# A change to a kernel

A Trainium2 kernel in raw Bass. Each change is traced through the code before it is run; then its result is given, and at the end why.

## The inputs

From the reference program:

~~~python
kernel_name = 'mk_macaron_d1_jaxref_r4_d79e43'
~~~

The reference program's inputs, by name, type and shape:

~~~text
L0_attn_x: float32 [16, 512, 256]
L0_attn_wq: float32 [256, 256]
L0_attn_w_down: float32 [256, 128]
L0_attn_wk_up: float32 [128, 256]
L0_attn_wv_up: float32 [128, 256]
L0_attn_wo: float32 [256, 256]
L0_ffn_gate_w: float32 [64, 256]
L0_ffn_gate_b: float32 [64]
L0_ffn_w1: float32 [64, 176, 256]
L0_ffn_w2: float32 [64, 256, 176]
L0_ffn_w3: float32 [64, 176, 256]
L0_ffn_ws1: float32 [352, 256]
L0_ffn_ws2: float32 [256, 352]
L0_ffn_ws3: float32 [352, 256]
~~~

## The kernel

This version passes the check below. Parts that the changes do not touch are left out, as marked.

~~~python
import concourse.bass as bass
from concourse import mybir
from contextlib import ExitStack
F32 = mybir.dt.float32
BF16 = mybir.dt.bfloat16
I32 = mybir.dt.int32
U32 = mybir.dt.uint32
ALU = mybir.AluOpType
ACT = mybir.ActivationFunctionType
AX = mybir.AxisListType
P = 128
B, T, D = 16, 512, 256
TOK = B * T
NT = T // P
DC = D // P
E, K, CAP = 64, 6, 128
# ... lines 17 to 24 left out
H, HD = 16, 16
# ... lines 26 to 49 left out
def wait_count(eng, semaphore, count):
    if not isinstance(count, int) or count > 0:
        eng.wait_ge(semaphore, count)
# ... lines 53 to 61 left out
def open_handover(nc, ctx, tag, arrivals, layer):
    to = Handover()
    to.x_loaded, to.x_rounds = arrivals.x_loaded, layer * B // XR
# ... lines 65 to 68 left out
    to.weights_loaded = [ctx.enter_context(nc.semaphore(f"{tag}_weights_loaded{s}")) for s in range(LANES)]
# ... lines 70 to 75 left out
def route_and_share(nc, w, dram, src, acc, tag, to, odd=None):
    N = B
    with ExitStack() as ctx:
        def sb(name, shape, dt=F32):
            return ctx.enter_context(nc.sbuf_tensor(f"{tag}_{name}", shape, dt))
        def ps(name, shape, dt=F32):
            return ctx.enter_context(nc.psum_tensor(f"{tag}_{name}", shape, dt))
        def sem(name):
            return ctx.enter_context(nc.semaphore(f"{tag}_{name}"))
# ... lines 85 to 92 left out
        xnT = sb("xnT", [P, DC, T])
        logitsT = sb("logitsT", [E, T])
# ... lines 95 to 102 left out
        topf = sb("topf", [P, NT, K], BF16)
        pick = sb("pick", [P, NT, K, E], BF16)
# ... lines 105 to 109 left out
        prod = sb("prod", [P, NT, K, E], BF16)
        rank = sb("rank", [P, NT, K], BF16)
        at_slot = sb("at_slot", [P, NT, CAP, K], BF16)
        who = sb("who", [P, NT, K, 2, E], BF16)
        slot_no = sb("slot_no", [P, CAP, K], BF16)
        silu = [sb(f"silu{n}", [P, T]) for n in range(RING)]
        hidden = [sb(f"hidden{j}", [P, T]) for j in range(3)]
# ... lines 117 to 119 left out
        p_turn = ps("p_turn", [P, T])
        p_gate = ps("p_gate", [P, 2, NT, E])
        p_table = ps("p_table", [P, T])
        p_up = [[ps(f"p_up{n}{g}", [P, T]) for g in range(2)] for n in range(RING)]
# ... lines 124 to 130 left out
        turned = sem("turned")
# ... lines 132 to 153 left out
        def later(i, u, steps):
            return i + (u + steps) // XR, (u + steps) % XR
# ... lines 156 to 158 left out
        with nc.Block(no_gpsimd_drain=True) as block:
            @block.sync
            def _(sp):
# ... lines 162 to 167 left out
                def chunk(c, i, u, left):
# ... lines 169 to 177 left out
                    if odd is not None:
# ... lines 179 to 183 left out
                if odd is not None:
                    sp.wait_ge(odd_zeroed, 16 * N)
            @block.gpsimd
            def _(pool):
# ... lines 188 to 194 left out
            @block.scalar
            def _(act):
                def evacuate(c, h):
                    act.wait_ge(turned, DC * c + h + 1)
# ... lines 199 to 210 left out
                def exponents(c):
                    act.wait_ge(max_ready, c + 1)
                    for t in range(NT):
                        ins = nc.scalar.activation(expd[:, t, :], p_gate[:, 0, t, :], ACT.Exp, bias=negmax[:, t:t + 1],
# ... lines 215 to 255 left out
            @block.vector
            def _(dve):
                nc.vector.memset(earlier[:], 0.0)
                nc.vector.memset(zero[:], 0.0)
                nc.vector.tensor_scalar(slot_no[:], w.iota_slot[:].unsqueeze(2).to_broadcast([P, CAP, K]),
# ... lines 261 to 275 left out
                def slots(c):
                    wait_count(dve, table_added, c)
                    for r in range(2):
                        nc.vector.tensor_tensor(at_slot[:, 2 * r:2 * r + 2, :, :],
                                                slot_no[:].unsqueeze(1).to_broadcast([P, 2, CAP, K]),
                                                rank[:, 2 * r:2 * r + 2, :].unsqueeze(2).to_broadcast([P, 2, CAP, K]),
# ... lines 282 to 289 left out
                def chunk(c, i, u, left):
# ... lines 291 to 312 left out
                    nc.vector.tensor_copy(topf[:], topi[:, :, 0:K])
                    wait_count(dve, who_ready, c)
                    dve.drain()
                    nc.vector.tensor_tensor(pick[:].rearrange("p t k e -> p (t k) e"),
                                            expert_no[:].unsqueeze(1).to_broadcast([P, NT * K, E]),
                                            topf[:].rearrange("p t k -> p (t k)").unsqueeze(2).to_broadcast([P, NT * K, E]),
# ... lines 319 to 330 left out
                    nc.vector.tensor_tensor(prod[:], pick[:], capped[:].unsqueeze(2).to_broadcast([P, NT, K, E]), ALU.mult)
# ... lines 332 to 354 left out
            @block.tensor
            def _(pe):
                def turn(c, h):
# ... lines 358 to 362 left out
                    last.then_inc(turned, 1)
                def up(c, j):
# ... lines 365 to 368 left out
                    for g, ws in enumerate((ws1T, ws3T)):
# ... lines 370 to 379 left out
                def add_to_table(c):
                    pe.wait_ge(slots_ready, 2 * c + 2)
                    pe.wait_ge(who_ready, c + 1)
                    for t in range(NT):
                        for k in range(K):
# ... lines 385 to 431 left out
def experts(nc, w, dram, accs, tag, to, pre=None):
    with ExitStack() as ctx:
        def sb(name, shape, dt=F32):
            return ctx.enter_context(nc.sbuf_tensor(f"{tag}_{name}", shape, dt))
        def ps(name, shape, dt=F32):
            return ctx.enter_context(nc.psum_tensor(f"{tag}_{name}", shape, dt))
        def sem(name):
            return ctx.enter_context(nc.semaphore(f"{tag}_{name}"))
# ... lines 440 to 451 left out
        turned = sem("turned")
# ... lines 453 to 458 left out
        with nc.Block(no_gpsimd_drain=True) as block:
            @block.sync
            def _(sp):
                if pre:
                    load_attention(sp, w, dram, pre)
# ... lines 464 to 467 left out
            @block.gpsimd
            def _(pool):
                def gather(e, s):
                    nc.gpsimd.indirect_dma_start(
                        out=got[s][:], out_offset=None, in_=dram.rows,
# ... lines 473 to 480 left out
                for u in range(2):
                    pool.wait_ge(to.rows_stored[u], 16 * B // 2)
                for e in range(LANES):
                    gather(e, e)
                for u in range(XR):
                    pool.wait_ge(to.acc_stored[u], 16 * B // XR)
# ... lines 487 to 496 left out
            @block.scalar
            def _(act):
# ... lines 499 to 506 left out
            @block.vector
            def _(dve):
                def bring(e, q, s):
                    dve.wait_ge(turned, e + 1)
# ... lines 511 to 520 left out
                if pre:
                    set_up_attention(nc, dve, pre)
                pipeline(dve, bring, multiply, scale)
            @block.tensor
            def _(pe):
                def turn(e, q, s):
# ... lines 527 to 529 left out
                    ins.then_inc(turned, 1)
# ... lines 531 to 545 left out
def pipeline(eng, first, second, third):
    first(0, 0, 0)
    first(1, 0, 1)
    second(0, 0, 0)
    with eng.Fori(0, E // LANES - 1) as q:
        for s in range(LANES):
            first(LANES * q + s + 2, q + (s + 2) // LANES, (s + 2) % LANES)
            second(LANES * q + s + 1, q + (s + 1) // LANES, (s + 1) % LANES)
            third(LANES * q + s, q, s)
    last = E // LANES - 1
    for s in range(LANES):
        e = E - LANES + s
        if s + 2 < LANES:
            first(e + 2, last, s + 2)
        if s + 1 < LANES:
            second(e + 1, last, s + 1)
        third(e, last, s)
GROUP = 4
QUADS = H // GROUP
HP = 32
MASK = 4
ROWS = HD + MASK
PAGE = 64
SCALE = HD ** -0.5
RING_BANKS, OUT_BANKS, BUFFERS = 6, 2, 3
def score_pieces(group):
    if group == "A":
        return [(0, 3, 0, 512)]
    if group == "B":
# ... lines 575 to 592 stand in the diff
NEXT_INPUT = [(0.47, ("SUM",)), (0.60, ("STATS", 0)), (0.64, ("STATS", 1)), (0.68, ("STATS", 2)), (0.78, ("STATS", 3)),
# ... lines 594 to 604 stand in the diff
    total, done, spread = sum(SHARE[step[0]] for step in main), 0, []
    for step in main:
        spread.append((done / total, step))
        done += SHARE[step[0]]
    return steps_of(spread + list(placed))
def of_batch(b, steps):
    return [(b, step) for step in steps]
def at_places(b, placed):
    return [(at, (b, step)) for at, step in placed]
# ... lines 614 to 641 stand in the diff
    def __init__(self, banks):
        self.banks, self.n = banks, 0
    def next(self):
        bank, used = self.n % self.banks, self.n // self.banks
        self.n += 1
        return bank, used
class Prepared:
    pass
def open_attention(nc, ctx, tag):
    def sb(name, shape, dt=F32):
        return ctx.enter_context(nc.sbuf_tensor(f"{tag}_{name}", shape, dt, side="right"))
    pre = Prepared()
    pre.wq, pre.w_down = sb("wq", [P, DC, D]), sb("w_down", [P, DC, P])
    pre.wk, pre.wv = sb("wk", [P, D]), sb("wv", [P, D])
    pre.wo = sb("wo", [P, DC, D])
    pre.cos, pre.sin = sb("cos", [P, T]), sb("sin", [P, T])
    pre.qs = [sb(f"qs{u}", [P, QUADS, T]) for u in range(BUFFERS)]
    pre.ks = [sb(f"ks{u}", [P, QUADS, T]) for u in range(BUFFERS)]
    pre.v = [sb(f"v{u}", [P, NT, H, HP]) for u in range(2)]
    pre.mask_placed = ctx.enter_context(nc.semaphore(f"{tag}_mask_placed"))
    pre.weights_loaded = ctx.enter_context(nc.semaphore(f"{tag}_attention_weights_loaded"))
    return pre
def group_rows(h, first, last):
    return slice(HP * h + first, HP * h + last)
def load_attention(sp, w, dram, pre):
    for to, fro in ((pre.wq, dram.wq), (pre.w_down, dram.w_down), (pre.wk, dram.wk), (pre.wv, dram.wv),
                    (pre.wo, dram.wo), (pre.cos, dram.cos), (pre.sin, dram.sin)):
        sp.dma_start(to[:], fro).then_inc(pre.weights_loaded, 16)
    for u in range(BUFFERS):
        for h in range(GROUP):
            sp.dma_start(pre.qs[u][group_rows(h, HD, ROWS), :, :],
                         dram.mask[0:MASK, 0:T].unsqueeze(1).to_broadcast([MASK, QUADS, T])
                         ).then_inc(pre.mask_placed, 16)
            sp.dma_start(pre.ks[u][group_rows(h, HD, ROWS + 1), :, :],
                         dram.mask[0:MASK + 1, T:2 * T].unsqueeze(1).to_broadcast([MASK + 1, QUADS, T])
                         ).then_inc(pre.mask_placed, 16)
def set_up_attention(nc, dve, pre):
    for u in range(2):
        nc.vector.memset(pre.v[u][:], 0.0)
    dve.drain()
    for u in range(2):
        nc.vector.memset(pre.v[u][:, :, :, HD:HD + 1], 1.0)
def attention(nc, w, dram, src, odd, dst, tag, pre):
    with ExitStack() as ctx:
        def sb(name, shape, dt=F32):
            return ctx.enter_context(nc.sbuf_tensor(f"{tag}_{name}", shape, dt))
        def ps(name, shape, dt=F32):
            return ctx.enter_context(nc.psum_tensor(f"{tag}_{name}", shape, dt))
        def sem(name):
            return ctx.enter_context(nc.semaphore(f"{tag}_{name}"))
        wq, w_down, wk, wv, wo, cos, sin = pre.wq, pre.w_down, pre.wk, pre.wv, pre.wo, pre.cos, pre.sin
        qs, ks, v = pre.qs, pre.ks, pre.v
# ... lines 694 to 697 left out
        xnT = sb("xnT", [P, DC, T])
        latT = sb("latT", [P, T])
        wait_here = sb("wait_here", [P, 1])
        swapped = [sb(f"swapped{n}", [P, T]) for n in range(2)]
        qk = [sb(f"qk{r}", [P, T]) for r in range(4)]
        probs = [sb(f"probs{n}", [P, T]) for n in range(3 * GROUP)]
        outT = [sb(f"outT{n}", [P, T]) for n in range(OUT_BANKS)]
        rsum = sb("rsum", [P, NT, 4])
        attn = sb("attn", [P, NT, D])
        attnT = sb("attnT", [P, DC, T])
        smax = sb("smax", [P, NT, H])
        smaxT = [sb(f"smaxT{n}", [H // 2, T]) for n in range(2)]
        p_ring = [ps(f"p_ring{n}", [P, T]) for n in range(RING_BANKS)]
        p_out = [ps(f"p_out{n}", [P, T]) for n in range(OUT_BANKS)]
        p_score = p_misc = p_ring
        pairs_ready = sem("pairs_ready")
        x_loaded, x_summed, x_stored = sem("x_loaded"), sem("x_summed"), sem("x_stored")
        residual_loaded = sem("residual_loaded")
        stats_ready, scales_ready, xn_ready = sem("stats_ready"), sem("scales_ready"), sem("xn_ready")
        rope_ready = sem("rope_ready")
        stack_loaded = [sem(f"stack_loaded{e}") for e in range(2)]
        bank_ready = [sem(f"bank_ready{n}") for n in range(RING_BANKS)]
        bank_free = [sem(f"bank_free{n}") for n in range(RING_BANKS)]
        misc_ready = score_ready = bank_ready
        misc_free = score_free = bank_free
        smax_loaded = [sem(f"smax_loaded{e}") for e in range(2)]
        quad_done, outT_ready = sem("quad_done"), sem("outT_ready")
        result_stored = [sem(f"result_stored{n}") for n in range(2)]
        def maxima(step, b):
# ... lines 727 to 734 stand in the diff
            misc = scores = Rotation(RING_BANKS)
            for b, steps in TURNS:
                turn(b, b % 2, steps, misc, scores)
        with nc.Block(no_gpsimd_drain=True) as block:
            @block.sync
            def _(sp):
                def load_x(n):
                    sp.dma_start(x[:], src[n]).then_inc(x_loaded, 16)
                    sp.dma_start(x_odd[:], odd[n]).then_inc(x_loaded, 16)
                def store_x(n):
                    sp.wait_ge(x_summed, n + 1)
                    sp.dma_start(src[n], x[:]).then_inc(x_stored, 16)
                load_x(0)
                store_x(0)
                sp.wait_ge(x_stored, 16)
                sp.dma_start(residual[0][:], src[0]).then_inc(residual_loaded, 16)
                last_scores = {}
                def stack(r, j):
                    e, to = r // 2, (qs if r in Q_TILES else ks)[j % BUFFERS]
                    if (j - BUFFERS, e) in last_scores:
                        bank, used = last_scores[j - BUFFERS, e]
                        sp.wait_ge(score_ready[bank], used + 1)
                    sp.wait_ge(rope_ready, 4 * j + r + 1)
                    for h in range(GROUP):
                        sp.dma_start(to[group_rows(h, 0, HD), 2 * e:2 * e + 2, :],
                                     qk[r][group_rows(h, 0, HP), :]).then_inc(stack_loaded[e], 16)
                def turn(b, u, steps, misc, scores):
                    n, j = b + 1, b + 2
# ... lines 763 to 772 stand in the diff
                        if step[0] == "SUM":
                            store_x(j + 1)
                        if step[0] == "STACK":
                            stack(step[1], j)
                        elif step[0] == "MAX":
                            e, of = maxima(step, b)
                            sp.wait_ge(misc_free[m], used + 1)
                            sp.dma_start(qs[of % BUFFERS][ROWS:P:HP, 2 * e:2 * e + 2, :],
                                         smaxT[e][:]).then_inc(smax_loaded[e], 16)
                        elif step == ("WO", 1):
                            sp.wait_ge(misc_free[m], used + 1)
                            sp.dma_start(dst[b - 1], residual[1 - u][:]).then_inc(result_stored[1 - u], 16)
                            if b < B:
                                wait_count(sp, result_stored[u], 16 * (b // 2))
                                sp.wait_ge(x_stored, 16 * b + 16)
                                sp.dma_start(residual[u][:], src[b]).then_inc(residual_loaded, 16)
                turns(sp, turn)
                for n in range(2):
                    sp.wait_ge(result_stored[n], 16 * B // 2)
            @block.gpsimd
            def _(pool):
                def scales(n):
                    wait_count(pool, xn_ready, n)
                    pool.wait_ge(stats_ready, n + 1)
                    token_scales(nc, pool, mv, rstd, shift, w).then_inc(scales_ready, 1)
                def add_odd(n):
                    pool.wait_ge(x_loaded, 32 * n + 32)
                    nc.gpsimd.tensor_tensor(x[:], x[:], x_odd[:], ALU.add).then_inc(x_summed, 1)
                def turn(b, u, steps, misc, scores):
                    n, j = b + 1, b + 2
# ... lines 803 to 810 stand in the diff
                            continue
                        elif step[0] == "SWAP":
                            r = step[1]
                            if j == 0 and r == 2:
                                pool.wait_ge(pre.weights_loaded, 16 * 7)
                            pool.wait_ge(pairs_ready, 4 * j + r + 1)
                            if j == 0:
                                pool.wait_ge(rope_ready, 2)
                            nc.gpsimd.tensor_tensor(swapped[r % 2][:], swapped[r % 2][:], sin[:], ALU.mult)
                            nc.gpsimd.tensor_tensor(qk[r][:], qk[r][:], cos[:], ALU.mult)
                            pool.drain()
                            nc.gpsimd.tensor_tensor(qk[r][:], qk[r][:], swapped[r % 2][:], ALU.add
                                                    ).then_inc(rope_ready, 1)
                        elif step == ("STATS", NT - 1):
                            scales(j + 1)
                nc.gpsimd.tensor_tensor(rstd[:], w.eps[:], w.minus_half[:], ALU.pow)
                pool.drain()
                scales(0)
                turns(pool, turn)
            @block.scalar
            def _(act):
                def normalise(n):
                    act.wait_ge(x_stored, 16 * n + 16)
                    act.wait_ge(scales_ready, n + 1)
                    token_normalise(nc, x, rstd, shift, x).then_inc(xn_ready, 1)
                def turn(b, u, steps, misc, scores):
                    n, j = b + 1, b + 2
                    def bank():
                        m, used = misc.next()
# ... lines 840 to 851 stand in the diff
                            act.wait_ge(quad_done, QUADS * b + g + 1)
                            nc.scalar.copy(outT[g % OUT_BANKS][:], p_out[g % OUT_BANKS][:]).then_inc(outT_ready, 1)
                        elif kind == "XT":
                            m, use = bank()
                            act.wait_ge(misc_ready[m], use)
                            nc.scalar.copy(xnT[:, step[1], :], p_misc[m][:]).then_inc(misc_free[m], 1)
                        elif kind in ("Q", "K"):
                            r = (Q_TILES if kind == "Q" else K_TILES)[step[1]]
                            m, use = bank()
                            wait_count(act, stack_loaded[step[1]], 2 * GROUP * 16 * j)
                            act.wait_ge(misc_ready[m], use)
                            nc.scalar.copy(qk[r][:], p_misc[m][:]).then_inc(misc_free[m], 1)
                        elif kind == "LAT":
                            m, use = bank()
                            act.wait_ge(misc_ready[m], use)
                            nc.scalar.copy(latT[:], p_misc[m][:]).then_inc(misc_free[m], 1)
                        elif kind == "V":
                            m, use = bank()
                            act.wait_ge(misc_ready[m], use)
                            for s in range(2):
                                ins = nc.scalar.copy(v[1 - u][:, 2 * step[1] + s, :, 0:HD],
                                                     p_misc[m][:, s * D:(s + 1) * D].rearrange("p (h d) -> p h d", d=HD))
                            ins.then_inc(misc_free[m], 1)
                        elif kind == "AT":
                            m, use = bank()
                            act.wait_ge(misc_ready[m], use)
                            nc.scalar.copy(attnT[:, step[1], :], p_misc[m][:]).then_inc(misc_free[m], 1)
                        elif kind == "MAX":
                            m, use = bank()
                            e, of = maxima(step, b)
                            wait_count(act, smax_loaded[e], 16 * of)
                            act.wait_ge(misc_ready[m], use)
                            nc.scalar.copy(smaxT[e][:], p_misc[m][0:H // 2, :]).then_inc(misc_free[m], 1)
                        elif kind in MISC_STEPS:
                            misc.next()
                        if kind == "NORM":
                            normalise(j + 1)
                normalise(0)
                turns(act, turn)
            @block.vector
            def _(dve):
                swap_pairs = [i ^ 2 for i in range(32)]
                def statistics(n, t):
                    if t == 0 and n:
                        dve.wait_ge(x_summed, n + 1)
                        wait_count(dve, scales_ready, n)
                    nc.vector.bn_stats(stats[:, t, :], x[:, t, :])
                    if t == NT - 1:
                        dve.drain()
                        for k in range(NT):
                            ins = nc.vector.bn_aggr(mv[:, k, :], stats[:, k, :])
                        ins.then_inc(stats_ready, 1)
                dve.wait_ge(x_loaded, 32)
                nc.vector.tensor_tensor(x[:], x[:], x_odd[:], ALU.add).then_inc(x_summed, 1)
                dve.drain()
                for t in range(NT):
                    statistics(0, t)
                written, turned = {}, {}
                def turn(b, u, steps, misc, scores):
                    n, j = b + 1, b + 2
# ... lines 912 to 924 stand in the diff
                                    ins = nc.vector.tensor_reduce(
                                        smax[:, 1, at_head:at_head + 2],
                                        p_score[s][:].rearrange("p (q t) -> p q t", q=2), AX.X, ALU.max)
                                else:
                                    for _, t, at, length in score_pieces(group):
                                        ins = nc.vector.tensor_reduce(smax[:, t, at_head:at_head + 1],
                                                                      p_score[s][:, at:at + length], AX.X, ALU.max)
                                ins.then_inc(score_free[s], 1)
                        elif kind == "MAX":
                            turned[step[1]] = misc_ready[m], use + 1
                        elif kind in ("Q", "K"):
                            written[(Q_TILES if kind == "Q" else K_TILES)[step[1]]] = misc_free[m], use + 1
                        elif kind == "SWAP":
                            r = step[1]
                            dve.drain()
                            wait_count(dve, rope_ready, 4 * j + max(r - 1, 0))
                            dve.wait_ge(*written[r])
                            nc.vector.tensor_copy(wait_here[:], w.ident[:, 0:1])
                            nc.vector.stream_shuffle(swapped[r % 2][:], qk[r][:], swap_pairs).then_inc(pairs_ready, 1)
                            if j == 0 and r < 2:
                                if r == 0:
                                    dve.wait_ge(pre.weights_loaded, 16 * 7)
                                nc.vector.tensor_tensor(qk[r][:], qk[r][:], cos[:], ALU.mult)
                                dve.drain()
                                nc.vector.tensor_tensor(swapped[r][:], swapped[r][:], sin[:], ALU.mult)
# ... lines 950 to 952 left out
                        elif kind == "STATS":
                            statistics(j + 1, step[1])
                        elif kind == "OUT":
# ... lines 956 to 959 left out
                            dve.drain()
                            nc.vector.tensor_tensor(
                                attn[:, :, g * 4 * HD:(g + 1) * 4 * HD].rearrange("p t (h d) -> p t h d", d=HD),
                                out[:, :, :, 0:HD], rsum[:].unsqueeze(3).to_broadcast([P, NT, 4, HD]),
                                ALU.mult).then_inc(misc_free[m], 1)
                            dve.drain()
                        elif kind == "WO":
                            r = step[1]
                            dve.wait_ge(residual_loaded, 16 * b)
                            dve.wait_ge(misc_ready[m], use + 1)
                            nc.vector.tensor_tensor(residual[1 - u][:, 2 * r:2 * r + 2, :],
                                                    p_misc[m][:].rearrange("p (t d) -> p t d", t=2),
                                                    residual[1 - u][:, 2 * r:2 * r + 2, :], ALU.add
                                                    ).then_inc(misc_free[m], 1)
                turns(dve, turn)
            @block.tensor
            def _(pe):
                pe.wait_ge(pre.weights_loaded, 16 * 7)
                freed, maxima_read = {}, {}
                def turn(b, u, steps, misc, scores):
                    n, j = b + 1, b + 2
                    def take_misc():
                        m, used = misc.next()
                        wait_count(pe, misc_free[m], used)
                        freed[step] = m, used + 1
# ... lines 985 to 1030 stand in the diff
                            read = freed[e, group, 0 if group == "C" else second]
                            pe.wait_ge(score_free[read[0]], read[1])
                            for q, back, at, length in score_pieces(group):
                                if group == "C" and q != second:
                                    continue
                                t = NT - 1 - back
                                for h in range(GROUP):
                                    ins = nc.tensor.matmul(p_out[g % OUT_BANKS][h * HP:(h + 1) * HP, t * P:T],
                                                           v[b % 2][:, t, GROUP * g + h, :],
                                                           probs[probs_at(group) + h][:, at:at + length],
                                                           start=(group == "A"), stop=True,
                                                           skip_group_check=True)
                            if group == "B":
                                ins.then_inc(quad_done, 1)
                        elif kind == "OUT":
                            g = step[1]
                            pe.wait_ge(outT_ready, QUADS * batch_of(step, b) + g + 1)
                            m = take_misc()
                            for t in range(NT):
                                ins = nc.tensor.transpose(p_misc[m][:, t * P:(t + 1) * P],
                                                          outT[g % OUT_BANKS][:, t * P:(t + 1) * P], w.ident[:])
                            ins.then_inc(misc_ready[m], 1)
                        elif kind == "AT":
                            m = take_misc()
                            if step[1] == 0:
                                wait_read(("OUT", 3))
# ... lines 1057 to 1060 left out
                        elif kind == "WO":
# ... lines 1062 to 1071 left out
                        elif kind == "MAX":
                            m = take_misc()
                            e, of = maxima(step, b)
                            pe.wait_ge(*maxima_read[e])
# ... lines 1076 to 1080 left out
                        elif kind == "XT":
# ... lines 1082 to 1087 left out
                        elif kind in ("Q", "LAT"):
                            weights = {"Q": wq, "LAT": w_down}[kind]
# ... lines 1090 to 1096 left out
                        elif kind == "K":
                            m = take_misc()
                            if step == ("K", 0):
# ... lines 1100 to 1103 left out
                        elif kind == "V":
# ... lines 1105 to 1113 left out
def load_resident(nc, ctx, dram):
    def sb(name, shape, dt=F32):
        return ctx.enter_context(nc.sbuf_tensor(name, shape, dt))
# ... lines 1117 to 1130 left out
    w.before = sb("before", [P, P], BF16)
    w.ones = sb("ones", [P, P], BF16)
    w.ones_row = sb("ones_row", [P, T], BF16)
# ... lines 1134 to 1139 left out
    with nc.Block() as block:
        @block.sync
        def _(sp):
# ... lines 1143 to 1148 left out
            sp.dma_start(dram.rows[DUMMY:DUMMY + P, :], blank[:]).then_inc(wrote, 16)
# ... lines 1150 to 1153 left out
        @block.vector
        def _(dve):
# ... lines 1156 to 1169 left out
def program(nc, dram):
    with ExitStack() as ctx:
# ... lines 1172 to 1174 left out
        with ExitStack() as layer:
            to = open_handover(nc, layer, "h1", arrivals, 0)
            route_and_share(nc, w, dram, dram.x_chunks, dram.acc1_chunks, "f1", to, dram.odd_chunks)
            pre = open_attention(nc, middle, "p")
            experts(nc, w, dram, dram.accs[0:2], "e1", to, pre)
        attention(nc, w, dram, dram.acc1_chunks, dram.odd_chunks, dram.mid, "a", pre)
# ... lines 1181 to 1185 left out
def kernel(**inputs):
# ... lines 1187 to 1191 left out
    def put(name, a):
        a = np.ascontiguousarray(a)
        arrays[name] = a
        return nc.dram_tensor(name, a.shape, mybir.dt.from_np(a.dtype), kind="ExternalInput").ap()
# ... lines 1196 to 1202 left out
    dram.ws1T = put("ws1T_in", halves(np.concatenate([g["ffn_ws1"], g["ffn_gate_w"][0:EG]]).T))
    dram.ws3T = put("ws3T_in", halves(np.concatenate([g["ffn_ws3"], g["ffn_gate_w"][EG:E]]).T))
    dram.ws2T = put("ws2T_in", g["ffn_ws2"].T)
# ... lines 1206 to 1210 left out
    dram.before = put("before_in", np.triu(np.ones((P, P), np.float32), 1))
# ... lines 1212 to 1219 left out
    def scratch(name, shape, dt=F32):
        return nc.dram_tensor(name, shape, dt, kind="Internal").ap()
    dram.rows = scratch("rows", [TOK + P, ROW])
    dram.accs = [scratch(f"acc{n}", [TOK + P, D]) for n in range(2)]
    dram.rows_chunks = dram.rows[0:TOK, :].rearrange(chunked, p=P, t=NT)
    dram.acc1_chunks, dram.odd_chunks = [a[0:TOK, :].rearrange(chunked, p=P, t=NT) for a in dram.accs]
    dram.mid = scratch("mid", [TOK, D]).rearrange(chunked, p=P, t=NT)
    def heads_inside(a):
        return a.reshape(-1, 2, 2, GROUP, HD).transpose(0, 1, 3, 4, 2).reshape(-1, D)
# ... lines 1229 to 1234 left out
    angle = np.outer(np.arange(T, dtype=np.float32), inv)
    dram.cos = put("cos_in", np.tile(np.repeat(np.cos(angle).T, 4, axis=0), (GROUP, 1)).astype(np.float32))
    signed = np.stack([-np.sin(angle).T, np.sin(angle).T], axis=1).reshape(HD, T)
    dram.sin = put("sin_in", np.tile(np.repeat(signed, 2, axis=0), (GROUP, 1)).astype(np.float32))
    mask = np.zeros((MASK + 1, 2 * T), np.float32)
    mask[MASK, T:] = -1
    for t in range(NT):
        mask[t, t * P:t * P + PAGE] = 1
        mask[t, T + t * P + PAGE:T + (t + 1) * P] = -2.0 ** 60
    dram.mask = put("mask_in", mask)
    out = nc.dram_tensor("out", (TOK + P, D), F32, kind="ExternalOutput").ap()
    dram.out_rows = out
    dram.out_chunks = out[0:TOK, :].rearrange(chunked, p=P, t=NT)
    dram.accs.append(dram.out_rows)
    program(nc, dram)
    got = run_bass_kernel_spmd(nc, [arrays], core_ids=[0])
    return got.results[0]["out"][0:TOK].reshape(B, T, D)
~~~

## The check

Each version is built for the chip and then run in the instruction-level simulator with its race detector on. The run must end, and the outputs must be finite and agree with the reference within bounds. A version can fail by a data race, a semaphore race, a deadlock, NaN or inf, wrong values, a read of memory that it has not written, or a refusal by the build. The simulator fills memory that was never written with NaN and refuses most reads of bytes that still belong to an earlier tile.

## Change 1, to the kernel above

~~~diff
--- before.py
+++ after.py
@@ -575,18 +575,34 @@
         return [(0, 2, 0, 384), (0, 0, 384, 128)]
     return [(0, 1, 0, 256), (1, 1, 256, 256)]
 Q_TILES, K_TILES = (0, 2), (1, 3)
-MAXIMA_ORDER = [("A", 0), ("B", 0), ("A", 1), ("B", 1), ("C", 0)]
-def maxima_of(e):
-    return [("S1", e, group, second) for group, second in MAXIMA_ORDER]
-def probs_of(e, entering=False):
-    steps = [("S2", e, "A", 0)]
-    if entering:
-        steps += [("PV", e - 1, "B", 1)]
-    steps += [("S2", e, "C", 0), ("PV", e, "A", 0)]
-    if entering:
-        steps += [("OUT", 2 * e - 1)]
-    return steps + [("S2", e, "B", 0), ("PV", e, "C", 0), ("S2", e, "A", 1), ("PV", e, "B", 0), ("S2", e, "B", 1),
-                    ("PV", e, "A", 1), ("PV", e, "C", 1), ("OUT", 2 * e)]
+ORDER = [("A", 0), ("C", 0), ("B", 0), ("A", 1), ("B", 1)]
+def bursts(maxima, probs, group, second):
+    if probs is None:
+        return [("SS", maxima + (group, second, (0, 1, 2, 3)), None)]
+    if maxima is None:
+        return [("SS", None, (probs, group, second, (0, 1, 2, 3)))]
+    return [("SS", maxima + (group, second, (0, 1)), (probs, group, second, (2, 3))),
+            ("SS", maxima + (group, second, (2, 3)), (probs, group, second, (0, 1)))]
+def passes(maxima, probs, entering=False):
+    steps = []
+    for group, second in ORDER:
+        steps += bursts(maxima, probs, group, second)
+        if probs is None:
+            continue
+        if (group, second) == ("A", 0) and entering:
+            steps += [("PV", probs - 1, "B", 1)]
+        elif (group, second) == ("C", 0):
+            steps += [("PV", probs, "A", 0)] + [("OUT", 2 * probs - 1)] * entering
+        elif (group, second) == ("B", 0):
+            steps += [("PV", probs, "C", 0)]
+        elif (group, second) == ("A", 1):
+            steps += [("PV", probs, "B", 0)]
+        elif (group, second) == ("B", 1):
+            steps += [("PV", probs, "A", 1), ("PV", probs, "C", 1), ("OUT", 2 * probs)]
+    return steps
+def both_halves(ahead):
+    maxima = (lambda e: (ahead, e)) if ahead else (lambda e: None)
+    return passes(maxima(0), 0) + passes(maxima(1), 1, True) + [("PV", 1, "B", 1)]
 PROJECT = [(0.03, ("XT", 0)), (0.055, ("XT", 1)), (0.09, ("LAT", 0)), (0.13, ("Q", 0)), (0.16, ("SWAP", 0)),
            (0.18, ("K", 0)), (0.22, ("SWAP", 1)), (0.30, ("Q", 1)), (0.31, ("STACK", 0)), (0.34, ("SWAP", 2)),
            (0.38, ("K", 1)), (0.40, ("STACK", 1)), (0.42, ("SWAP", 3)), (0.52, ("STACK", 2)), (0.62, ("STACK", 3))]
@@ -594,11 +610,9 @@
               (0.87, ("NORM",))]
 VALUES = [(0.02, ("V", 0)), (0.07, ("V", 1))]
 TAIL = [(0.11, ("OUT", QUADS - 1)), (0.25, ("AT", 0)), (0.30, ("AT", 1)), (0.44, ("WO", 0)), (0.53, ("WO", 1))]
-ALL_MAXIMA = maxima_of(0) + maxima_of(1)
-MAXIMA = ([((n + 0.5) / len(ALL_MAXIMA), step) for n, step in enumerate(ALL_MAXIMA)] + [(0.60, ("MAX", 0))])
+MAXIMA = [(0.56, ("MAX", 0))]
 LATE_MAXIMA = [(0.08, ("MAX", 1))]
-OUTPUTS = probs_of(0) + probs_of(1, True) + [("PV", 1, "B", 1)]
-SHARE = {"S1": 4, "S2": 4, "PV": 1, "OUT": 1}
+SHARE = {"SS": 4, "PV": 1, "OUT": 1}
 def steps_of(placed):
     return [step for _, step in sorted(placed, key=lambda p: p[0])]
 def place(main, placed):
@@ -614,28 +628,28 @@
 def from_to(first, last, steps):
     return [(first + (last - first) * n / len(steps), step) for n, step in enumerate(steps)]
 ENTERING = PROJECT + NEXT_INPUT
-FULL_TURN = place(OUTPUTS, VALUES + TAIL + ENTERING + MAXIMA + LATE_MAXIMA)
+FULL_TURN = place(both_halves(1), VALUES + TAIL + ENTERING + MAXIMA + LATE_MAXIMA)
 FIRST_INPUT = of_batch(-2, [("XT", 0), ("XT", 1), ("Q", 0), ("LAT", 0), ("SWAP", 0), ("K", 0), ("STACK", 0),
                             ("SWAP", 1), ("Q", 1), ("K", 1), ("SWAP", 2), ("STACK", 1), ("SWAP", 3), ("SUM",),
                             ("STACK", 2), ("STATS", 0), ("STATS", 1), ("STATS", 2), ("STATS", 3), ("STACK", 3),
                             ("NORM",)])
 FIRST_SCORES = steps_of(
-    from_to(0.0, 0.36, of_batch(-1, maxima_of(0))) + from_to(0.36, 0.72, of_batch(-1, maxima_of(1)))
-    + from_to(0.52, 1.0, of_batch(0, probs_of(0) + [("PV", 0, "B", 1), ("OUT", 1)]))
-    + at_places(0, [(0.78, ("MAX", 1))])
+    from_to(0.0, 0.34, of_batch(0, passes((0, 0), None)))
+    + from_to(0.46, 1.0, of_batch(0, passes((0, 1), 0) + [("PV", 0, "B", 1), ("OUT", 1)]))
     + at_places(-1, [(0.01, ("V", 0)), (0.03, ("V", 1)), (0.05, ("XT", 0)), (0.08, ("XT", 1)), (0.11, ("LAT", 0)),
                      (0.15, ("Q", 0)), (0.17, ("SWAP", 0)), (0.20, ("K", 0)), (0.25, ("SWAP", 1)), (0.30, ("Q", 1)),
-                     (0.33, ("K", 1)), (0.35, ("STACK", 0)), (0.40, ("MAX", 0)), (0.41, ("SWAP", 2)),
-                     (0.46, ("STACK", 1)), (0.54, ("SWAP", 3)), (0.58, ("SUM",)), (0.61, ("STACK", 2)),
+                     (0.33, ("K", 1)), (0.35, ("MAX", 0)), (0.36, ("SWAP", 2)), (0.37, ("STACK", 0)),
+                     (0.42, ("SWAP", 3)), (0.46, ("STACK", 1)), (0.54, ("SUM",)), (0.61, ("STACK", 2)),
                      (0.70, ("STATS", 0)), (0.73, ("STATS", 1)), (0.76, ("STATS", 2)), (0.80, ("STATS", 3)),
                      (0.82, ("STACK", 3)), (0.90, ("NORM",))]))
-SECOND_SCORES = place(probs_of(1) + [("PV", 1, "B", 1)], VALUES + ENTERING + MAXIMA)
+SECOND_SCORES = place(passes((1, 0), None) + passes((1, 1), 1) + [("PV", 1, "B", 1)],
+                      VALUES + ENTERING + [(-0.01, ("MAX", 1)), (0.45, ("MAX", 0))])
 TURNS = ([(b, [step]) for b, step in FIRST_INPUT + FIRST_SCORES]
          + [(0, SECOND_SCORES)]
          + [(b, FULL_TURN) for b in range(1, B - 3)]
-         + [(B - 3, place(OUTPUTS, VALUES + TAIL + PROJECT + MAXIMA + LATE_MAXIMA)),
-            (B - 2, place(OUTPUTS, VALUES + TAIL + MAXIMA + LATE_MAXIMA)),
-            (B - 1, place(OUTPUTS, TAIL + LATE_MAXIMA)),
+         + [(B - 3, place(both_halves(1), VALUES + TAIL + PROJECT + MAXIMA + LATE_MAXIMA)),
+            (B - 2, place(both_halves(1), VALUES + TAIL + MAXIMA + LATE_MAXIMA)),
+            (B - 1, place(both_halves(0), TAIL + LATE_MAXIMA)),
             (B, steps_of(TAIL))])
 MISC_STEPS = {"XT", "Q", "LAT", "K", "V", "OUT", "AT", "WO", "MAX"}
 class Rotation:
@@ -727,8 +741,15 @@
             return (0, b + 1) if step[1] == 0 else (1, b)
         def batch_of(step, b):
             return b - 1 if step == TAIL[0][1] else b
-        def take_banks(scores):
-            return [scores.next() for h in range(GROUP)]
+        def take_banks(step, scores):
+            of_maxima, of_probs = [], []
+            for n in range(GROUP):
+                if step[2] is None or (step[1] is not None and n % 2 == 0):
+                    of_maxima.append(scores.next())
+                else:
+                    of_probs.append(scores.next())
+            return (list(zip(step[1][-1], of_maxima)) if step[1] else [],
+                    list(zip(step[2][-1], of_probs)) if step[2] else [])
         def probs_at(group):
             return {"A": 0, "B": GROUP, "C": 2 * GROUP}[group]
         def turns(eng, turn):
@@ -763,10 +784,10 @@
                     for step in steps:
                         if step[0] in MISC_STEPS:
                             m, used = misc.next()
-                        if step[0] in ("S1", "S2"):
-                            place = take_banks(scores)[GROUP - 1]
-                            if step[0] == "S2":
-                                last_scores[b, step[1]] = place
+                        if step[0] == "SS":
+                            of_probs = take_banks(step, scores)[1]
+                            if of_probs:
+                                last_scores[b, step[2][0]] = of_probs[-1][1]
                         if step == ("XT", 1) and j + 1 < B:
                             sp.wait_ge(misc_free[m], used + 1)
                             load_x(j + 1)
@@ -803,8 +824,8 @@
                     for step in steps:
                         if step[0] in MISC_STEPS:
                             misc.next()
-                        if step[0] in ("S1", "S2"):
-                            take_banks(scores)
+                        if step[0] == "SS":
+                            take_banks(step, scores)
                         if step[0] == "SUM":
                             add_odd(j + 1)
                         elif step[0] == "SWAP" and j == 0 and step[1] < 2:
@@ -840,12 +861,10 @@
                         return m, used + 1
                     for step in steps:
                         kind = step[0]
-                        if kind == "S1":
-                            take_banks(scores)
-                        elif kind == "S2":
-                            for h, (s, used) in enumerate(take_banks(scores)):
+                        if kind == "SS":
+                            for h, (s, used) in take_banks(step, scores)[1]:
                                 act.wait_ge(score_ready[s], used + 1)
-                                nc.scalar.activation(probs[probs_at(step[2]) + h][:], p_score[s][:], ACT.Exp,
+                                nc.scalar.activation(probs[probs_at(step[2][1]) + h][:], p_score[s][:], ACT.Exp,
                                                      scale=SCALE).then_inc(score_free[s], 1)
                         elif kind == "PV" and step[2] == "B":
                             g = 2 * step[1] + step[3]
@@ -912,13 +931,14 @@
                     for step in steps:
                         kind = step[0]
                         m, use = misc.next() if kind in MISC_STEPS else (None, None)
-                        if kind == "S2":
-                            take_banks(scores)
-                        elif kind == "S1":
-                            _, e, group, second = step
-                            if step == maxima_of(e)[0] and e in turned:
+                        if kind == "SS":
+                            of_maxima = take_banks(step, scores)[0]
+                            if not of_maxima:
+                                continue
+                            _, e, group, second, heads = step[1]
+                            if (group, second, heads[0]) == ("A", 0, 0) and e in turned:
                                 dve.wait_ge(*turned[e])
-                            for h, (s, used) in enumerate(take_banks(scores)):
+                            for h, (s, used) in of_maxima:
                                 at_head = e * H // 2 + 2 * h + second
                                 dve.wait_ge(score_ready[s], used + 1)
                                 if group == "C":
@@ -985,46 +1005,45 @@
                         return m
                     def wait_read(of):
                         pe.wait_ge(misc_free[freed[of][0]], freed[of][1])
-                    def take_scores():
-                        banks = take_banks(scores)
-                        for s, used in banks:
-                            wait_count(pe, score_free[s], used)
-                        return banks
                     for step in steps:
                         kind = step[0]
-                        if kind == "S1":
-                            _, e, group, second = step
-                            if step == maxima_of(e)[0]:
-                                pe.wait_ge(stack_loaded[e], 2 * GROUP * 16 * (n + 1))
-                                if n == 0 and e == 0:
-                                    pe.wait_ge(pre.mask_placed, 16 * 2 * GROUP * BUFFERS)
-                            banks = take_scores()
-                            queries, keys = qs[n % BUFFERS], ks[n % BUFFERS]
-                            for q, t, at, length in score_pieces(group):
-                                for h, (s, used) in enumerate(banks):
-                                    rows, quad = group_rows(h, 0, ROWS), 2 * e + second + q
-                                    ins = nc.tensor.matmul(p_score[s][:, at:at + length],
-                                                           queries[rows, quad, t * P:(t + 1) * P],
-                                                           keys[rows, quad, 0:length], start=True, stop=True)
+                        if kind == "SS":
+                            of_maxima, of_probs = take_banks(step, scores)
+                            tiles = []
+                            if of_maxima:
+                                ahead, e, group, second, heads = step[1]
+                                if (group, second, heads[0]) == ("A", 0, 0):
+                                    pe.wait_ge(stack_loaded[e], 2 * GROUP * 16 * (b + ahead + 1))
+                                    if b + ahead == 0 and e == 0:
+                                        pe.wait_ge(pre.mask_placed, 16 * 2 * GROUP * BUFFERS)
+                                u = (b + ahead) % BUFFERS
+                                tiles += [(h, s, used, "maxima", qs[u], ks[u], ROWS, 2 * e + second)
+                                          for h, (s, used) in of_maxima]
+                                maxima_read[e] = score_free[of_maxima[-1][1][0]], of_maxima[-1][1][1] + 1
+                            if of_probs:
+                                e, group, second, heads = step[2]
+                                if (group, second) == ("A", 0):
+                                    pe.wait_ge(smax_loaded[e], 16 * (b + 1))
+                                u = b % BUFFERS
+                                tiles += [(h, s, used, "probs", qs[u], ks[u], ROWS + 1, 2 * e + second)
+                                          for h, (s, used) in of_probs]
+                                freed[e, group, second] = of_probs[-1][1][0], of_probs[-1][1][1] + 1
+                            for _, s, used, _, _, _, _, _ in tiles:
+                                wait_count(pe, score_free[s], used)
+                            for q, block, at, length in score_pieces(group):
+                                for h, s, used, which, queries, keys, rows, quad in tiles:
+                                    of = group_rows(h, 0, rows)
+                                    if which == "maxima":
+                                        ins = nc.tensor.matmul(p_score[s][:, at:at + length],
+                                                               queries[of, quad + q, block * P:(block + 1) * P],
+                                                               keys[of, quad + q, 0:length], start=True, stop=True)
+                                    else:
+                                        t = NT - 1 - block
+                                        ins = nc.tensor.matmul(p_score[s][:, at:at + length],
+                                                               keys[of, quad + q, t * P:(t + 1) * P],
+                                                               queries[of, quad + q, t * P:T], start=True, stop=True)
                                     if at + length == T:
                                         ins.then_inc(score_ready[s], 1)
-                            maxima_read[e] = score_free[s], used + 1
-                        elif kind == "S2":
-                            _, e, group, second = step
-                            if step == probs_of(e)[0]:
-                                pe.wait_ge(smax_loaded[e], 16 * (b + 1))
-                            banks = take_scores()
-                            queries, keys = qs[b % BUFFERS], ks[b % BUFFERS]
-                            for q, back, at, length in score_pieces(group):
-                                t = NT - 1 - back
-                                for h, (s, used) in enumerate(banks):
-                                    rows, quad = group_rows(h, 0, ROWS + 1), 2 * e + second + q
-                                    ins = nc.tensor.matmul(p_score[s][:, at:at + length],
-                                                           keys[rows, quad, t * P:(t + 1) * P],
-                                                           queries[rows, quad, t * P:T], start=True, stop=True)
-                                    if at + length == T:
-                                        ins.then_inc(score_ready[s], 1)
-                            freed[e, group, second] = s, used + 1
                         elif kind == "PV":
                             _, e, group, second = step
                             g = 2 * e + second
~~~

### Trace

1. Hunks in order.
 - Schedule: `MAXIMA_ORDER`, `maxima_of` and `probs_of` become `ORDER`, `bursts`, `passes` and `both_halves`. S1 and S2 become one "SS" step of four banks.
 - Placement: `MAXIMA` keeps only MAX 0, at 0.56. `SHARE` gets "SS". `FULL_TURN`, `FIRST_SCORES`, `SECOND_SCORES` and `TURNS` are rebuilt, and in the first scores MAX 0, SWAP 2, SWAP 3, STACK 0 and SUM move.
 - `take_banks` now deals banks of `p_ring` to maxima and probs.
 - SP and Pool: `last_scores` and bank counting.
 - ACT: exponents into `probs`. DVE: maxima into `smax`.
 - PE: score matmuls, `freed`, `maxima_read`, and waits on `stack_loaded`, `smax_loaded`, `mask_placed` and `score_free`.

2. Tuple shapes. A split burst is `("SS", (ahead, e, group, second, heads), (probs, group, second, heads))`. DVE and PE unpack five and four fields in that form, and ACT uses `step[2][1]`, which is the group. The zero half `probs=0` is tested with `is None`, and `(0, 0)` is a nonempty tuple, so neither is mistaken for absent.

3. Bank dealing. Split: n=0,2 go to maxima and n=1,3 to probs, two each, zipped with two heads. Maxima only: `step[2] is None` gives all four. Probs only: the condition is false four times. Every engine calls `take_banks` for every SS, so the shared rotation over 6 banks stays aligned. A first burst from n=0 takes banks 0 and 2 for maxima, 1 and 3 for probs; the next takes 4 and 0 for maxima, 5 and 1 for probs. Bank 0's second use has used=1, so PE's `wait_count(pe, score_free[s], used)` needs DVE's first release. A bank may be released by DVE once and by ACT the next time, but PE waits for each release before the next use, so increments on one semaphore are ordered.

4. Matmul shapes. For probs, A has block 3, t=0, width 512. B has block 2, t=1, width 384, then block 0, t=3, width 128. C has block 1, t=2, width 256 twice. These equal `length`. Maxima read `keys[..., 0:length]` with a 128-column stationary. `score_ready` rises once per tile, at `at + length == T`. Maxima heads (0,1) sit beside probs heads (2,3): four row groups, four banks. The Trainium skill requires TensorE writes of different row tiles to use different banks at one time; here they do.

5. Is `freed` enough when the heads come in two bursts? It ends at head 1 of the second burst, heads (2,3) having been exponentiated earlier by ACT. The skill calls ACT strict FIFO, so a wait on the later `score_free` covers all four. PV then reads a complete `probs` group.

6. Can ACT overwrite `probs` before PV has read it?
 - A,1 scores come after PV A,0, which follows C,0.
 - B,0 of half 1 comes after PV(0,B,1), which follows A,0.
 - B,1 follows PV B,0. C of the next half follows PV C,1. A,0 of the next half follows PV A,1.

 ACT waits `score_ready` from a matmul issued after that PV, and the skill states that matmuls complete in program order. Closed.

7. `p_out`: PV g with start on A needs the copy of g-2. PE has passed OUT(g-2), which waits `outT_ready`. OUT(0) ends half 0 before PV(1,A,0), and OUT(1) follows C,0 of half 1 before PV(1,A,1). OUT(3) of the previous batch stands at 0.11. A full turn's total is 46+48+1=95, and PV(0,A,1) stands at 43/95=0.45. In the last turn the total is 55 and PV(0,A,1) is still later than 0.11. Holds.

8. `attn`: AT stands at 0.25 and 0.30; OUT(0) at 45/95=0.47, and in the last turn 25/55=0.45. DVE's write waits a transpose issued after AT. The order holds.

9. Maxima through a full turn b. Batch b+1, e=0 ends by 46/95=0.48, before MAX 0 at 0.56, which returns `(0, b + 1)`. Batch b+1, e=1 fills half 2. MAX 1 at 0.08 of the next turn returns `(1, b)` for it. PE's MAX waits `maxima_read[e]`, the last burst of B,1 heads (2,3); DVE is FIFO too. Probs e=0 wait `smax_loaded[0] >= 16*(b+1)`, met by the previous turn's MAX 0; e=1 is met by this turn's MAX 1.

10. Overwriting `smax`: DVE waits `turned[e]` at `(group, second, heads[0]) == ("A", 0, 0)`, and maxima heads (0,1) are always the first burst. For e=1, turn b's MAX 1 is recorded at 0.08, before half 2. For e=0, the previous MAX 0 is recorded.

11. First trips. `passes((0, 0), None)` gives five steps at 0.0 to 0.272; MAX 0 at 0.35 has b=-1, so of=0. Scores from 0.46 wait `smax_loaded[0] >= 16`. Maxima (0,1) go with them, needing `stack_loaded[1] >= 128`, from the first input. In `SECOND_SCORES`, MAX 1 at -0.01 has of=0 and precedes everything. Maxima (1,0) take 20 of 67 (0.30), MAX 0 at 0.45 follows with of=1. Probs e=1 wait `smax_loaded[1] >= 16`. Turn 1's MAX 1 has of=1, so no batch is skipped or repeated.

12. `stack_loaded` needs 128*(b+ahead+1)=128*(b+2) in full turns; stacks of batch b+1 are placed in turn b-1. Could batch b+2's DMAs fill that count early? ACT's Q copy waits `2 * GROUP * 16 * j` on the same semaphore before the next `qk` exists, so all of the older batch has landed by then.

13. Stack reuse: batch j=b+2 overwrites buffer (b-1)%3, while maxima and probs read (b+1)%3 and b%3. SP waits `last_scores[b-1, e]`, whose final entry is the last probs tile of B,1's second burst. Maxima of b-1 are a turn older. Row 20 written by MAX lies outside the maxima's 20 rows, and MAX 1 touches quads 2:4 while probs e=0 read 0:2.

14. Moved places in the first scores: MAX 0 (0.35), SWAP 2 (0.36), STACK 0 (0.37), SWAP 3 (0.42), SUM (0.54). SWAP 2 waits `rope_ready` 4*1+1=5, from SWAP 0. SUM at 0.54 follows the load at XT 1 and precedes STATS at 0.70. Does any engine wait for a later step? All waits traced name earlier steps or the same step on another engine, so no cycle appears.

15. Last turns: B-3 keeps PROJECT, providing batch B-1's stacks; B-2 makes its maxima; B-1 uses `both_halves(0)`, with maxima None. DVE's `continue` skips nothing further.

16. PE now assigns `u` inside `turn`, replacing the parameter. The printed PE lines use `v[b % 2]`, not `u`; several PE steps are left out, so that cannot be closed completely.

17. Forecast: no fault stands on the printed lines. The riskiest access is ACT writing `probs` in split bursts while PV reads older ones; it is closed by `act.wait_ge(score_ready[s], used + 1)` on matmuls queued behind that PV. A pass is expected.

Verdict before the run: it passes the check (chance of passing: 86 in 100).

### Result

The version passed the check.

## Why change 1 passed

A near version deadlocked:

~~~text
DeadlockException: Deadlock detected!
simulate(): machine quiescent with 25 timeline(s) still parked — deadlock:
  core 0 I-10522: parked on SemWait { wait: SyncWait { sync_type: semaphore, id: 189, ant_name: Some("a_smax_loaded1"), wait_mode: sem_ge_imm, wait_value: Some(16), wait_reg: None }, receive_overhead_ns: 12 }
  core 0 I-4698: parked on SemWait { wait: SyncWait { sync_type: semaphore, id: 183, ant_name: Some("a_bank_free1"), wait_mode: sem_ge_imm, wait_value: Some(15), wait_reg: None }, receive_overhead_ns: 0 }
[cut]
~~~

From that version to this one:

~~~diff
--- before.py
+++ after.py
@@ -643,6 +643,6 @@
                      (0.70, ("STATS", 0)), (0.73, ("STATS", 1)), (0.76, ("STATS", 2)), (0.80, ("STATS", 3)),
                      (0.82, ("STACK", 3)), (0.90, ("NORM",))]))
-SECOND_SCORES = place(passes((1, 0), 1) + [("PV", 1, "B", 1)] + passes((1, 1), None),
-                      VALUES + ENTERING + [(0.05, ("MAX", 1)), (0.74, ("MAX", 0))])
+SECOND_SCORES = place(passes((1, 0), None) + passes((1, 1), 1) + [("PV", 1, "B", 1)],
+                      VALUES + ENTERING + [(-0.01, ("MAX", 1)), (0.45, ("MAX", 0))])
 TURNS = ([(b, [step]) for b, step in FIRST_INPUT + FIRST_SCORES]
          + [(0, SECOND_SCORES)]
~~~

The tightest place is the start of turn 0's `SECOND_SCORES`. The first probability burst of half 1 makes PE execute `pe.wait_ge(smax_loaded[e], 16 * (b + 1))`, here `smax_loaded[1] >= 16`. That count comes only from SP's DMA for `("MAX", 1)`, whose data PE itself must transpose first, in its own program order.

The near version began with `passes((1, 0), 1)`, so this burst stood at 0, with `("MAX", 1)` at 0.05. The main steps total 46+1+20 = 67, so only the first burst precedes 0.05; the next stands at 4/67 = 0.06. PE waited for a DMA whose producing step it had queued behind the wait. The message shows that wait: `a_smax_loaded1`, immediate 16. The park on `a_bank_free1` at 15 is likely another engine waiting downstream; the message names no engine.

Here `(-0.01, ("MAX", 1))` sorts first, and `passes((1, 0), None)` issues maxima only, so half 1's probabilities start at 20/67 = 0.30. The maxima they need, `(0, 1)` of batch 0, were made in `FIRST_SCORES`. The rule comes from the code: one engine's in-order stream must issue a producing step before the wait on its result. The message confirms it.

The trace in hindsight. Step 11 decided it: "MAX 1 at -0.01 has of=0 and precedes everything", then probs e=1 "wait `smax_loaded[1] >= 16`". That is the wait on which the near version parked. Step 14 tested for waits on later steps and found none among those traced.

Recounts agree: totals 95, 55 and 67, and 43/95 = 0.45, 45/95 = 0.47, 25/55 = 0.45.

Step 16 rested on left-out PE lines for `u`; the pass settles that doubt for the simulator's run. Step 6's ordering of `probs` also held there; a run on a chip is not run.

To carry over. When a hand-placed schedule is merged or reordered, list for each first burst the semaphore it waits on, and check that the step on the same engine which leads to that increment sorts strictly before it, in the start-up turns as well as in the steady one.
